# A change to a kernel

A Trainium2 kernel in Tile for eight cores. Each change is traced through the code before it is run; then its result is given, and at the end why.

## The inputs

From the reference program:

~~~python
kernel_name = 'mk_vit_tower_d1_tok_img1024_r4_5ddfb6'
~~~

The reference program's inputs, by name, type and shape, before any split over the cores:

~~~text
x: bfloat16 [128, 3, 224, 224]
L0_tok_W: bfloat16 [256, 768]
L0_tok_b: bfloat16 [256]
L0_attn_w_lqkv: bfloat16 [128, 384]
L0_attn_b_lqkv: bfloat16 [384]
L0_attn_w_gqkv: bfloat16 [128, 384]
L0_attn_b_gqkv: bfloat16 [384]
L0_attn_w_comp: bfloat16 [1024, 256]
L0_attn_b_comp: bfloat16 [256]
L0_attn_w_lproj: bfloat16 [128, 128]
L0_attn_b_lproj: bfloat16 [128]
L0_attn_w_gproj: bfloat16 [128, 128]
L0_attn_b_gproj: bfloat16 [128]
L0_attn_w_gate: bfloat16 [256, 2]
L0_attn_b_gate: bfloat16 [2]
L0_ffn_w_gate: bfloat16 [1024, 256]
L0_ffn_w_up: bfloat16 [1024, 256]
L0_ffn_w_down: bfloat16 [256, 1024]
~~~

## The kernel

This version passes the check below.

~~~python
import numpy as np
import ml_dtypes
import concourse.bass as bass
from concourse import mybir
from concourse.libnrt import (
    PhysicalAddress,
    get_dma_mask_from_physical,
    logical_to_physical_core_id,
)
F32 = mybir.dt.float32
BF16 = mybir.dt.bfloat16
FP16 = mybir.dt.float16
ACT = mybir.ActivationFunctionType
OP = mybir.AluOpType
AX = mybir.AxisListType.X
NIMG = 16
NTOK = 3136
NT = 25
BIG = -1.0e30
MAGIC = 1536.0
EPS_LN = 1e-5
def input_shard_spec():
    return {"x": (("core_a", "core_b", "hbm"), None, None, None)}
BOUNDS = {"l": (0, 32, 64, 96, 128, 160, 192, 193, 194, 195, 196), "g": (0, 25, 49, 74, 98, 123, 147, 172, 196)}
SELW = 240
SPLIT = {"l": (96, 128), "g": (98, 98)}
def _consts():
    n = np.arange(196)
    q, k = n[:, None], n[None, :]
    sel = np.zeros((128, SELW), np.float32)
    for g in range(4):
        for i in range(32):
            sel[32 * g + i, 104 + i] = 1.0
    bparts, boff = [sel], SELW
    kl = np.zeros((128, 128), np.float32)
    for g in range(4):
        for r in range(11):
            kl[r, 32 * g + 16 + r] = 1.0
    vm = np.ones((128, 4), np.float32)
    vm[0:60, 1] = 0.0
    hparts = [np.eye(128, dtype=np.float32), kl, vm]
    info = {}
    for name in ("l", "g"):
        bounds = BOUNDS[name]
        nblk = len(bounds) - 1
        blk = np.searchsorted(np.array(bounds), n, side="right") - 1
        qr = np.zeros((128, 196), np.float32)
        for i in range(nblk):
            qr[1 + i] = blk == i
        qr[32] = 1.0
        if name == "l":
            M = k > q
            BM = blk[None, :] > blk[:, None]
        else:
            img = n // 49
            diff = img[None, :] != img[:, None]
            M = diff | (k > q)
            BM = diff | (blk[None, :] > blk[:, None])
        kr = np.zeros((128, 196), np.float32)
        kr[0] = 1.0
        for i in range(nblk):
            kr[1 + i] = np.where(BM[bounds[i]], -30000.0, 0.0)
        hparts += [qr, kr]
        R = M & ~BM
        strips = []
        for swap in range(2):
            lst = []
            cut = bounds.index(SPLIT[name][swap])
            for rng in (range(0, cut), range(cut, nblk)):
                ent = []
                for b in rng:
                    lo, hi = bounds[b], bounds[b + 1]
                    if hi - lo == 1:
                        continue
                    blkm = R[lo:hi, lo:hi]
                    assert R[lo:hi].sum() == blkm.sum()
                    a = np.zeros((32, hi - lo), np.float32)
                    a[:hi - lo] = np.where(blkm.T if swap else blkm, BIG, 0.0)
                    bparts.append(np.tile(np.concatenate([a, a], axis=1), (4, 1)))
                    ent.append((lo, hi, boff))
                    boff += 2 * (hi - lo)
                lst.append(ent)
            strips.append(lst)
        info[name] = strips
    cb = np.concatenate(bparts, axis=1).astype(ml_dtypes.bfloat16)
    ch = np.concatenate(hparts, axis=1).astype(np.float16)
    return cb, ch, info
def kernel(tc, ins, outs):
    from contextlib import ExitStack
    with ExitStack() as es:
        _body(tc, ins, outs, es)
def _body(tc, ins, outs, es):
    from contextlib import ExitStack
    nc = tc.nc
    x = ins["x"]
    out = outs[0][:, :, :].rearrange("b n c -> (b n) c")
    V, S, G, P = nc.vector, nc.scalar, nc.gpsimd, nc.tensor
    pid = nc.sync.partition_id()
    cb, ch, minfo = _consts()
    cbd = nc.inline_tensor(cb, name="kconstb")
    chd = nc.inline_tensor(ch, name="kconsth")
    const = es.enter_context(tc.tile_pool(name="const", bufs=1))
    work = es.enter_context(tc.tile_pool(name="work", bufs=2))
    small = es.enter_context(tc.tile_pool(name="small", bufs=4))
    sc = es.enter_context(tc.tile_pool(name="sc", bufs=3, space=bass.MemoryType.PSUM))
    mm = es.enter_context(tc.tile_pool(name="mm", bufs=2, space=bass.MemoryType.PSUM))
    def mmt(dt=F32, n=512):
        return mm.tile([128, n], dt, name="mmt", tag="mm")
    def sct():
        return sc.tile([128, 2, 512], F32, name="sct", tag="sc")
    ctb = const.tile([128, cb.shape[1]], BF16, name="ctb")
    cth = const.tile([128, ch.shape[1]], FP16, name="cth")
    wraw = const.tile([128, 2, 768], BF16, name="wraw")
    nc.sync.dma_start(out=wraw[:], in_=ins["L0_tok_W"][:, :].rearrange("(n p) d -> p n d", p=128))
    nc.sync.dma_start(out=cth[:], in_=chd[:, :])
    sel = ctb[:, 0:SELW]
    ident16 = cth[:, 0:128]
    kl = cth[:, 128:256]
    qrow = {"l": cth[:, 260:456], "g": cth[:, 652:848]}
    krow = {"l": cth[:, 456:652], "g": cth[:, 848:1044]}
    vmask = const.tile([128, 2], F32, name="vmask")
    V.tensor_copy(out=vmask[:], in_=cth[:, 256:258])
    identb = const.tile([128, 128], BF16, name="identb")
    V.tensor_copy(out=identb[:], in_=ident16)
    ones = const.tile([128, 128], BF16, name="ones")
    V.memset(ones[:], 1.0)
    ones16 = const.tile([128, 128], FP16, name="ones16")
    V.memset(ones16[:], 1.0)
    onesf = const.tile([128, 128], F32, name="onesf")
    V.memset(onesf[:], 1.0)
    mhalf = const.tile([128, 4], F32, name="mhalf")
    V.memset(mhalf[:], -0.5)
    h = const.tile([128, NT, 256], F32, name="h")
    xT = const.tile([128, 2, NTOK], FP16, name="xT")
    OT = const.tile([128, NTOK], FP16, name="OT")
    OgT = const.tile([128, NTOK], FP16, name="OgT")
    segs = [(4 * k, min(4 * k + 4, NT)) for k in range(7)]
    SEGROWS = 20
    xes = ExitStack()
    xpool = xes.enter_context(tc.tile_pool(name="xpool", bufs=1))
    wtok = xpool.tile([128, 16, 256], BF16, name="wtok")
    NXB = 3
    xbufs = [xpool.tile([128, SEGROWS * 224], BF16, name=f"xs{k}") for k in range(NXB)]
    btok = small.tile([128, 2], BF16, name="btok")
    nc.sync.dma_start(out=btok[:], in_=ins["L0_tok_b"][:].rearrange("(n p) -> p n", p=128))
    def fill(k, p0, eng):
        t = xbufs[k]
        if eng is G:
            G.memset(t[p0:p0 + 32, :], 1.0)
        else:
            V.memset(t[p0:p0 + 32, :], 0.0)
            V.memset(t[p0:p0 + 32, :].rearrange("p (t j) -> p t j", j=16)[:, :, 0:1], 1.0)
    fill(0, 32, V)
    fill(0, 96, G)
    stg = xpool.tile([128, 8, 2, 2, 64], BF16, name="stg")
    G.memset(stg[:, :, :, :, 48:64], 0.0)
    def load_seg(s):
        t0, t1 = segs[s]
        xs = xbufs[s % NXB]
        base = []
        for half in range(2):
            a0, a1 = t0 + 2 * half, min(t0 + 2 * half + 2, t1)
            if a0 >= a1:
                continue
            r0, r1 = 128 * a0 // 14, -(-min(128 * a1, NTOK) // 14)
            base.append(14 * r0)
            r = r0
            while r < r1:
                b, nh = divmod(r, 14)
                e = min(r1, (b + 1) * 14)
                n = e - r
                for c in range(3):
                    src = x[b, c, :, :].rearrange("(nh i) w -> i nh w", i=16)[:, nh:nh + n, :]
                    d0 = (r - r0) * 224
                    p0 = 64 * half + 16 * c
                    nc.sync.dma_start(out=xs[p0:p0 + 16, d0:d0 + n * 224].rearrange("p (r w) -> p r w", w=224), in_=src)
                r = e
        return xs, base
    loads = {0: load_seg(0)}
    nc.sync.dma_start(out=ctb[:], in_=cbd[:, :])
    def prep_tok():
        for hf in range(2):
            for dup in range(2):
                for n in range(2):
                    src = wraw[:, n, :].rearrange("p (c j) -> p j c", j=16)[:, 8 * hf:8 * hf + 8, :]
                    V.tensor_copy(out=stg[:, :, n, dup, 0:48], in_=src)
            for dup in range(2):
                if hf == 0:
                    V.tensor_copy(out=stg[:, 0, :, dup, 48], in_=btok[:])
                else:
                    V.memset(stg[:, 0, :, dup, 48:49], 0.0)
            for j4 in range(2 * hf, 2 * hf + 2):
                ps = mmt(BF16, 1024)
                for jj in range(4):
                    for n in range(2):
                        P.transpose(ps[:, jj * 256 + n * 128:jj * 256 + n * 128 + 128], stg[:, 4 * (j4 % 2) + jj, n, :, :].rearrange("p s c -> p (s c)"), identb[:])
                psv = ps[:, :].rearrange("p (j o) -> p j o", j=4)
                S.copy(out=wtok[0:64, 4 * j4:4 * j4 + 4, :], in_=psv[0:64])
                V.tensor_copy(out=wtok[64:128, 4 * j4:4 * j4 + 4, :], in_=psv[64:128])
        fill(1, 32, V)
        fill(1, 96, G)
        fill(2, 32, V)
        fill(2, 96, G)
    def rstd_of(mv, nb, np_):
        rs = small.tile([128, 4], F32, name="rs")
        ve = small.tile([128, 4], F32, name="ve")
        G.tensor_scalar_add(ve[:np_, :nb], mv[:np_, :nb, 1], EPS_LN)
        G.tensor_tensor(out=rs[:np_, :nb], in0=ve[:np_, :nb], in1=mhalf[:np_, :nb], op=OP.pow)
        ng = small.tile([128, 4], F32, name="ng")
        G.tensor_scalar_mul(ng[:np_, :nb], mv[:np_, :nb, 0], -1.0)
        nm = small.tile([128, 4], F32, name="nm")
        G.tensor_tensor(out=nm[:np_, :nb], in0=ng[:np_, :nb], in1=rs[:np_, :nb], op=OP.mult)
        return rs, nm
    def tokw(i):
        return min(128, NTOK - 128 * i)
    seg_done = [False] * 7
    def seg_job(s):
        t0, t1 = segs[s]
        xs, base = loads[s]
        mv = small.tile([128, 4, 2], F32, name="mv1")
        ps = sct()
        nb = t1 - t0
        for q in range(min(2, nb)):
            for j in range(16):
                for half in range(2):
                    i = t0 + 2 * half + q
                    if i >= t1:
                        continue
                    w = tokw(i)
                    kk = 64
                    off = 16 * (128 * i - base[half])
                    p0 = 64 * half
                    lhs = xs[p0:p0 + kk, off:off + 16 * w].rearrange("p (t j) -> p t j", j=16)[:, :, j]
                    P.matmul(ps[:w, half, q * 256:(q + 1) * 256], lhs, wtok[p0:p0 + kk, j, :], start=(j == 0), stop=(j == 15))
                if j % 4 == 3 and j < 15:
                    yield
            if q == 0:
                yield
        yield
        if s + NXB < 7:
            loads[s + NXB] = load_seg(s + NXB)
        w0 = tokw(t0)
        for i in range(t0, t1):
            q, half = (i - t0) % 2, (i - t0) // 2
            st = small.tile([128, 6], F32, name="st")
            V.bn_stats(out=st[:w0, :], in_=ps[:w0, half, q * 256:(q + 1) * 256])
            V.bn_aggr(out=mv[:w0, i - t0, :], in_=st[:w0, :])
        if nb == 4:
            S.copy(out=h[:, t0:t1, :].rearrange("p (a q) c -> p a (q c)", a=2), in_=ps[:])
        else:
            S.copy(out=h[:w0, t0, :], in_=ps[:w0, 0, 0:256])
        rs, nm = rstd_of(mv, nb, w0)
        xns = []
        for i in range(t0, t1):
            w = tokw(i)
            xn = work.tile([128, 256], FP16, name="xn1", bufs=8)
            G.tensor_scalar(out=xn[:w, :], in0=h[:w, i, :], scalar1=rs[:w, i - t0:i - t0 + 1], scalar2=nm[:w, i - t0:i - t0 + 1], op0=OP.mult, op1=OP.add)
            xns.append(xn)
        for _ in range(8):
            yield
        pst = mmt(FP16, 1024)
        psv = pst[:].rearrange("p (c k) -> p c k", c=2)
        tot = 0
        for i in range(t0, t1):
            w = tokw(i)
            xn = xns[i - t0]
            for c in range(2):
                P.transpose(psv[:, c, tot:tot + w], xn[:w, c * 128:(c + 1) * 128], ident16[:w, :w])
            tot += w
        S.copy(out=xT[:, :, 128 * t0:128 * t0 + tot], in_=psv[:, :, :tot])
        seg_done[s] = True
        yield
    prep_tok()
    for s in range(1, NXB):
        loads[s] = load_seg(s)
    def attn_weights(wname, bname, tag):
        raw = const.tile([128, 384], BF16, name="raw" + tag)
        nc.sync.dma_start(out=raw[:], in_=ins[wname][:, :])
        wq = const.tile([128, 256], BF16, name="wq" + tag)
        wk = const.tile([128, 256], BF16, name="wk" + tag)
        V.memset(wq[:], 0.0)
        V.memset(wk[:], 0.0)
        v8 = lambda t: t.rearrange("p (h d) -> p h d", d=16)
        p8 = lambda t: t.rearrange("p (h d) -> p h d", d=32)[:, :, 0:16]
        V.tensor_scalar_mul(p8(wq[:]), v8(raw[:, 0:128]), 0.25)
        V.tensor_copy(out=p8(wk[:]), in_=v8(raw[:, 128:256]))
        br = const.tile([1, 384], BF16, name="br" + tag)
        nc.sync.dma_start(out=br[:], in_=ins[bname][:].unsqueeze(0))
        row = const.tile([1, 256], BF16, name="brow" + tag)
        V.memset(row[:], 0.0)
        V.tensor_scalar_mul(p8(row[:]), v8(br[:, 0:128]), 0.25)
        ps = mmt()
        P.matmul(ps[:, 0:1], br[:, 256:384], ones[0:1, 0:1], start=True, stop=True)
        bias = const.tile([128, 1], F32, name="bias" + tag)
        V.tensor_copy(out=bias[:], in_=ps[:, 0:1])
        klq = const.tile([128, 2, 128], FP16, name="klq" + tag)
        for t in range(2):
            V.tensor_copy(out=klq[:, t, :], in_=kl)
            V.tensor_copy(out=klq[32:33, t, :], in_=row[:, t * 128:(t + 1) * 128])
        return dict(wq=wq, wk=wk, wv=raw[:, 256:384], bv=bias[:, 0:1], klq=klq, qr=qrow[tag], kr=krow[tag], strips=minfo[tag])
    wl = attn_weights("L0_attn_w_lqkv", "L0_attn_b_lqkv", "l")
    wg_ = attn_weights("L0_attn_w_gqkv", "L0_attn_b_gqkv", "g")
    wcomp = const.tile([128, 8, 128], BF16, name="wcomp")
    nc.sync.dma_start(out=wcomp[:], in_=ins["L0_attn_w_comp"][:, 128:256].rearrange("(n p) c -> p n c", p=128))
    bcr = const.tile([1, 128], BF16, name="bcr")
    nc.sync.dma_start(out=bcr[:], in_=ins["L0_attn_b_comp"][128:256].unsqueeze(0))
    ps = mmt()
    P.matmul(ps[:, 0:1], bcr[:], ones[0:1, 0:1], start=True, stop=True)
    bcomp = const.tile([128, 1], F32, name="bcomp")
    V.tensor_copy(out=bcomp[:], in_=ps[:, 0:1])
    wgb = const.tile([128, 256, 2], BF16, name="wgb")
    nc.sync.dma_start(out=wgb[:], in_=ins["L0_attn_w_gate"][:, :].unsqueeze(0).to_broadcast([128, 256, 2]))
    wgd = const.tile([128, 256], F32, name="wgd")
    V.tensor_sub(out=wgd[:], in0=wgb[:, :, 0], in1=wgb[:, :, 1])
    bgb = const.tile([128, 2], BF16, name="bgb")
    nc.sync.dma_start(out=bgb[:], in_=ins["L0_attn_b_gate"][:].unsqueeze(0).to_broadcast([128, 2]))
    hbg = const.tile([128, 1], F32, name="hbg")
    V.tensor_sub(out=hbg[:], in0=bgb[:, 0:1], in1=bgb[:, 1:2])
    V.tensor_scalar_mul(hbg[:], hbg[:], 0.5)
    bm = const.tile([128, 257], FP16, name="bm")
    V.memset(bm[:], 0.0)
    brow = const.tile([1, 257], F32, name="browp")
    dlc = const.tile([1, 2], F32, name="dlc")
    def proj_weights(k, wname, bname, tag):
        wst = work.tile([128, 128], BF16, name="wst", bufs=1)
        nc.sync.dma_start(out=wst[:], in_=ins[wname][:, :])
        wp = const.tile([128, 129], FP16, name="wp" + tag)
        o0, fc = (1, 0) if k else (0, 128)
        wd = wgd[:, k * 128:(k + 1) * 128]
        V.tensor_copy(out=wp[:, o0:o0 + 128], in_=wst[:])
        tmp = work.tile([128, 128], F32, name="foldtmp")
        V.tensor_tensor(out=tmp[:], in0=wst[:], in1=wd, op=OP.mult)
        fs = small.tile([128, 1], F32, name="fs")
        V.tensor_reduce(out=fs[:], in_=tmp[:], axis=AX, op=OP.add)
        V.tensor_copy(out=wp[:, fc:fc + 1], in_=fs[:])
        bp = const.tile([1, 128], BF16, name="bp" + tag)
        nc.sync.dma_start(out=bp[:], in_=ins[bname][:].unsqueeze(0))
        V.tensor_copy(out=brow[:, k * 128:k * 128 + 128], in_=bp[:])
        tmp2 = work.tile([1, 128], F32, name="foldtmp2")
        V.tensor_tensor(out=tmp2[:], in0=bp[:], in1=wd[0:1, :], op=OP.mult)
        V.tensor_reduce(out=dlc[:, k:k + 1], in_=tmp2[:], axis=AX, op=OP.add)
        return wp
    wpl = proj_weights(0, "L0_attn_w_lproj", "L0_attn_b_lproj", "l")
    wpg = proj_weights(1, "L0_attn_w_gproj", "L0_attn_b_gproj", "g")
    V.tensor_tensor(out=brow[:, 256:257], in0=dlc[:, 0:1], in1=dlc[:, 1:2], op=OP.add)
    V.tensor_copy(out=bm[0:1, :], in_=brow[:])
    V.tensor_tensor(out=bm[32:33, :], in0=brow[:], in1=bm[0:1, :], op=OP.subtract)
    warmrow = const.tile([128, 512], BF16, name="warmrow")
    G.memset(warmrow[:], 0.0)
    TILE0 = (0, 68)
    vaugs = {"l": [], "g": []}
    pts_ = {"l": [], "g": []}
    mscs = []
    for kind, nbuf in (("l", 5), ("g", 2)):
        for b in range(nbuf):
            va = const.tile([128, 2, 8, 17], FP16, name=f"vaug{kind}{b}")
            G.memset(va[:], 1.0)
            if kind == "l":
                V.tensor_scalar_mul(va[:, 1, :, 16], va[:, 1, :, 16], vmask[:, 1:2])
            vaugs[kind].append(va)
    for kind, nbuf in (("l", 2), ("g", 1)):
        for b in range(nbuf):
            p0 = const.tile([128, 4, 2, 196], FP16, name=f"pt0{kind}{b}")
            p1 = const.tile([128, 4, 2, 128], FP16, name=f"pt1{kind}{b}")
            G.memset(p0[:], 1.0)
            G.memset(p1[:], 0.0 if kind == "l" else 1.0)
            pts_[kind].append((p0, p1))
    for b in range(3):
        mc = const.tile([128, 2, 2, 4, 32], FP16, name=f"msc{b}")
        G.memset(mc[:], 0.0)
        mscs.append(mc)
    pending = []
    def score_tile(lhs, rhs, r0, c0, ncol, strips, hp, post):
        sps = sct()
        mms = []
        first = True
        for lo, hi, off in strips:
            for gi in range(2):
                r = slice(32 * (2 * hp + gi), 32 * (2 * hp + gi) + 32)
                view = sps[:, gi, 0:2 * ncol].rearrange("p (t k) -> p t k", t=2)
                msk = ctb[r, off:off + 2 * (hi - lo)].rearrange("p (t k) -> p t k", t=2)
                mms.append((view[:, :, lo - c0:hi - c0], sel[r, 104 - (lo - r0):104 - (lo - r0) + 128], msk, first, False))
            first = False
        for t in range(2):
            for gi in range(2):
                r = slice(32 * (2 * hp + gi), 32 * (2 * hp + gi) + 32)
                mms.append((sps[:, gi, t * ncol:(t + 1) * ncol], lhs[r, t, r0:r0 + 128], rhs[r, t, c0:c0 + ncol], False, t == 1))
        pending.append((mms, lambda: post(sps)))
    def flush():
        k = 0
        while any(k < len(m) for m, _ in pending):
            for m, _ in pending:
                for o, l, r, st, sp in m[k:k + 2]:
                    P.matmul(o, l, r, start=st, stop=sp, skip_group_check=True)
            k += 2
        for _, post in pending:
            post()
        pending.clear()
    unit_done = {}
    def warm(ps, n):
        if n:
            P.matmul(ps[:, 0:n], identb[:], warmrow[:, 0:n], start=True, stop=True, skip_group_check=True)
    def unit_job(idx, key, src, w, OTd):
        glob = key[0] == "g"
        kd = key[0]
        kn_ = sum(u[0] == kd for u in units[:idx])
        va, msc = vaugs[kd][kn_ % len(vaugs[kd])], mscs[idx % 3]
        ptb = pts_[kd][kn_ % len(pts_[kd])]
        if glob:
            src = src()
        qps = mmt()
        warm(qps, 512)
        for t in range(2):
            P.matmul(qps[:, t * 196:(t + 1) * 196], w["wq"][:, t * 128:(t + 1) * 128], src, start=True, stop=False)
            P.matmul(qps[:, t * 196:(t + 1) * 196], w["klq"][:, t, :], w["qr"], start=False, stop=True)
        q0 = work.tile([128, 2, 196], FP16, name="q0", bufs=4)
        S.copy(out=q0[:], in_=qps[:, 0:392].rearrange("p (t n) -> p t n", t=2))
        kps = mmt()
        for t in range(2):
            P.matmul(kps[:, t * 196:(t + 1) * 196], w["wk"][:, t * 128:(t + 1) * 128], src, start=True, stop=False)
            P.matmul(kps[:, t * 196:(t + 1) * 196], kl, w["kr"], start=False, stop=True)
        kT = work.tile([128, 2, 196], FP16, name="kT", bufs=5)
        S.copy(out=kT[:], in_=kps[:, 0:392].rearrange("p (t n) -> p t n", t=2))
        yield
        yield
        vps = mmt()
        for ki in range(2):
            P.matmul(vps[:, ki * 128:(ki + 1) * 128], src[:, TILE0[ki]:TILE0[ki] + 128], w["wv"], start=True, stop=True)
        vv = vps[:, 0:256].rearrange("p (k h d) -> p k h d", k=2, d=16)
        if glob:
            S.copy(out=va[:, :, :, 0:16], in_=vv)
        else:
            S.copy(out=va[:, 0, :, 0:16], in_=vv[:, 0])
            S.activation(out=va[:, 1, :, 0:16], in_=vv[:, 1], func=ACT.Copy, scale=vmask[:, 1:2])
        yield
        yield
        sq, split = SPLIT[kd]
        for qi in range(2):
            ko, kn = (98 * qi, 98) if glob else (0, (sq, 196)[qi])
            for hp in range(2):
                hs = 1 - hp
                def rowmax(sps, qi=qi, hs=hs, kn=kn):
                    V.tensor_reduce(
                        out=msc[:, qi, :, 2 * hs:2 * hs + 2, 16].rearrange("p t g -> p g t"),
                        in_=sps[:, :, 0:2 * kn].rearrange("p g (t k) -> p g t k", t=2),
                        axis=AX, op=OP.max, negate=True)
                score_tile(q0, kT, TILE0[qi], ko, kn, w["strips"][0][qi], hs, rowmax)
                yield
        yield
        yield
        mps = mmt()
        warm(mps, 512)
        P.matmul(mps[:, 0:392], ident16, q0[:].rearrange("p t n -> p (t n)"), start=True, stop=False, skip_group_check=True)
        for qi in range(2):
            for t in range(2):
                m0, m1 = ((0, sq), (sq, 196))[qi]
                P.matmul(mps[:, t * 196 + m0:t * 196 + m1], msc[:, qi, t, :, :].rearrange("p g d -> p (g d)"), ident16[:, m0 - TILE0[qi]:m1 - TILE0[qi]], start=False, stop=True, skip_group_check=True)
        qa = work.tile([128, 2, 196], FP16, name="qa", bufs=3)
        S.copy(out=qa[:], in_=mps[:, 0:392].rearrange("p (t n) -> p t n", t=2))
        yield
        yield
        for ki in range(2):
            qo, qn, po = ((0, split if glob else 196, 0), (split, 196 - split, split - 68))[ki]
            for hp in range(2):
                def expo(sps, ki=ki, hp=hp, po=po, qn=qn):
                    S.activation(out=ptb[ki][:, 2 * hp:2 * hp + 2, :, po:po + qn], in_=sps[:, :, 0:2 * qn].rearrange("p g (t k) -> p g t k", t=2), func=ACT.Exp)
                score_tile(kT, qa, TILE0[ki], qo, qn, w["strips"][1][ki], hp, expo)
                yield
        yield
        pv = mmt()
        first = True
        for qi in range(2):
            for ki in range(qi + 1):
                if glob and ki != qi:
                    continue
                p0 = TILE0[qi] if ki == 0 else 0
                for hd in range(8):
                    t, g = hd // 4, hd % 4
                    P.matmul(pv[:, qi * 136 + hd * 17:qi * 136 + hd * 17 + 17], ptb[ki][:, g, t, p0:p0 + 128], va[:, ki, hd, :], start=first, stop=True, skip_group_check=True)
                    first = False
        on = work.tile([128, 16, 16], FP16, name="on")
        rc = small.tile([128, 16], F32, name="rc")
        pvv = pv[:, 0:272].rearrange("p (h d) -> p h d", d=17)
        V.reciprocal(out=rc[:], in_=pvv[:, :, 16])
        V.tensor_tensor(out=on[:], in0=pvv[:, :, 0:16], in1=rc[:].unsqueeze(2).to_broadcast([128, 16, 16]), op=OP.mult)
        yield
        yield
        ops = mmt()
        for qi in range(2):
            a0, a1 = ((0, split), (split - 68, 128))[qi]
            P.matmul(ops[:, TILE0[qi] + a0:TILE0[qi] + a1], on[:, 8 * qi:8 * qi + 8, :].rearrange("p h d -> p (h d)"), ident16[:, a0:a1], start=True, stop=True)
        if not glob:
            S.activation(out=OTd, in_=ops[:, 0:196], func=ACT.Identity, bias=w["bv"])
        else:
            S.activation(out=OTd.rearrange("p (k r) -> p k r", r=4), in_=ops[:, 0:196].unsqueeze(2).to_broadcast([128, 196, 4]), func=ACT.Identity, bias=w["bv"])
        for _ in range(2):
            yield
        unit_done[key] = True
        yield
    sw = const.tile([128, 3], F32, name="sw")
    scl = const.tile([128, NT, 2], F32, name="scl")
    wgT = const.tile([128, 2, 1024], BF16, name="wgT")
    wuT = const.tile([128, 2, 1024], BF16, name="wuT")
    wdT = const.tile([128, 8, 256], BF16, name="wdT")
    fspec = [("L0_ffn_w_gate", 256, 1024, wgT), ("L0_ffn_w_up", 256, 1024, wuT), ("L0_ffn_w_down", 1024, 256, wdT)]
    fraws = []
    def ffn_loads():
        for name, kin, kout, dst in fspec[len(fraws):len(fraws) + 2]:
            nr = kout // 128
            raw = work.tile([128, 2048], BF16, name="fraw", bufs=2)
            nc.sync.dma_start(out=raw[:].rearrange("p (n f) -> p n f", n=nr), in_=ins[name][:, :].rearrange("(n p) f -> p n f", p=128))
            fraws.append(raw)
    def ffn_weight_job():
        for k, (name, kin, kout, dst) in enumerate(fspec):
            nr = kout // 128
            nf = kin // 128
            raw = fraws[k]
            asum = small.tile([128, 2], F32, name="asum")
            for hf in range(2):
                V.tensor_reduce(out=asum[:, hf:hf + 1], in_=raw[:, hf * 1024:(hf + 1) * 1024], axis=AX, op=OP.add, apply_absolute_value=True)
                yield
            ps = mmt()
            P.matmul(ps[:, 0:2], onesf[:], asum[:], start=True, stop=True)
            tot = small.tile([128, 1], F32, name="atot")
            V.tensor_reduce(out=tot[:], in_=ps[:, 0:2], axis=AX, op=OP.add)
            V.tensor_scalar(out=sw[:, k:k + 1], in0=tot[:], scalar1=1.0 / (kin * kout), scalar2=1e-5, op0=OP.mult, op1=OP.max)
            inv = small.tile([128, 1], F32, name="winv")
            V.reciprocal(out=inv[:], in_=sw[:, k:k + 1])
            V.tensor_scalar_mul(sw[:, k:k + 1], sw[:, k:k + 1], 1.0 / 127.0)
            q = work.tile([128, 2048], FP16, name="fq", bufs=1)
            V.tensor_scalar(out=q[:], in0=raw[:], scalar1=inv[:], scalar2=MAGIC, op0=OP.mult, op1=OP.add)
            yield
            V.tensor_scalar(out=q[:], in0=q[:], scalar1=MAGIC + 1.0, scalar2=MAGIC - 1.0, op0=OP.min, op1=OP.max)
            yield
            if k == 0:
                ffn_loads()
            qv = q[:].rearrange("p (n f) -> p n f", n=nr)
            nn = min(8, nr)
            fw = 8 // nn
            for f0 in range(0, nf, fw):
                pt = mmt(FP16, 1024)
                for ff in range(fw):
                    for n in range(nn):
                        P.transpose(pt[:, (ff * nn + n) * 128:(ff * nn + n + 1) * 128], qv[:, n, (f0 + ff) * 128:(f0 + ff + 1) * 128], ident16)
                    if ff % 2 == 1 or nn == 8:
                        yield
                S.activation(out=dst[:, f0:f0 + fw, :], in_=pt[:, :].rearrange("p (f o) -> p f o", f=fw), func=ACT.Copy, bias=-MAGIC)
                yield
    xes2 = {}
    def late_pool():
        if not xes2:
            xes.close()
            late = es.enter_context(tc.tile_pool(name="late", bufs=2, reuse_waits="tile"))
            xes2["late"] = late
            xes2["osb"] = late.tile([128, NT, 256], BF16, name="osb", bufs=1)
        return xes2["late"]
    xqT = const.tile([128, 2, NTOK], BF16, name="xqT")
    batches = [list(range(4 * k, min(4 * k + 4, NT))) for k in range(7)]
    def project_job(bi):
        batch = batches[bi]
        nb = len(batch)
        i0 = batch[0]
        w = tokw(i0)
        pg = mmt()
        pp = sct()
        for i in batch:
            k = i - i0
            tl = slice(128 * i, 128 * i + w)
            P.matmul(pg[:w, k:k + 1], ones16[:, :w], bm[:, 256:257], start=(k == 0), stop=False, skip_group_check=True)
            P.matmul(pg[:w, k:k + 1], OT[:, tl], wpl[:, 128:129], start=False, stop=False, skip_group_check=True)
            P.matmul(pg[:w, k:k + 1], OgT[:, tl], wpg[:, 0:1], start=False, stop=True, skip_group_check=True)
        for i in batch:
            k = i - i0
            tl = slice(128 * i, 128 * i + w)
            o = pp[:w, k // 2, (k % 2) * 256:(k % 2) * 256 + 256]
            P.matmul(o, ones16[:, :w], bm[:, 0:256], start=(k % 2 == 0), stop=False, skip_group_check=True)
            P.matmul(o[:, 0:128], OT[:, tl], wpl[:, 0:128], start=False, stop=False, skip_group_check=True)
            P.matmul(o[:, 128:256], OgT[:, tl], wpg[:, 1:129], start=False, stop=True, skip_group_check=True)
        yield
        th = small.tile([128, 4], F32, name="th")
        S.activation(out=th[:w, :nb], in_=pg[:w, 0:nb], func=ACT.Tanh, scale=0.5, bias=hbg[:w, :])
        g = small.tile([128, 4, 2], F32, name="gates")
        V.tensor_scalar(out=g[:w, :nb, 0], in0=th[:w, :nb], scalar1=0.5, scalar2=0.5, op0=OP.mult, op1=OP.add)
        V.tensor_scalar(out=g[:w, :nb, 1], in0=th[:w, :nb], scalar1=-0.5, scalar2=0.5, op0=OP.mult, op1=OP.add)
        gp = work.tile([128, 4, 2, 128], F32, name="gp", bufs=2)
        V.tensor_tensor(out=gp[:w, :nb, :, :], in0=pp[:w, :, :].rearrange("p a (b c d) -> p (a b) c d", b=2, c=2)[:, :nb], in1=g[:w, :nb, :].unsqueeze(3).to_broadcast([w, nb, 2, 128]), op=OP.mult)
        for k in range(nb):
            G.tensor_tensor(out=h[:w, i0 + k, :], in0=h[:w, i0 + k, :], in1=gp[:w, k, :, :].rearrange("p c d -> p (c d)"), op=OP.add)
        yield
        yield
        yield
        yield
        mv = small.tile([128, 4, 2], F32, name="mv2")
        for i in batch:
            st = small.tile([128, 6], F32, name="st")
            V.bn_stats(out=st[:w, :], in_=h[:w, i, :])
            V.bn_aggr(out=mv[:w, i - i0, :], in_=st[:w, :])
            yield
        rs, nm = rstd_of(mv, nb, w)
        xn = work.tile([128, 4, 256], F32, name="xn2", bufs=1)
        for i in batch:
            k = i - i0
            G.tensor_scalar(out=xn[:w, k, :], in0=h[:w, i, :], scalar1=rs[:w, k:k + 1], scalar2=nm[:w, k:k + 1], op0=OP.mult, op1=OP.add)
            yield
        yield
        mx = small.tile([128, 4], F32, name="mx")
        for k in range(nb):
            V.tensor_reduce(out=mx[:w, k:k + 1], in_=xn[:w, k, :], axis=AX, op=OP.max, apply_absolute_value=True)
        V.tensor_scalar_max(mx[:w, :nb], mx[:w, :nb], 1e-5)
        V.tensor_scalar_mul(scl[:w, i0:i0 + nb, 0], mx[:w, :nb], sw[:w, 0:1])
        V.tensor_scalar_mul(scl[:w, i0:i0 + nb, 1], mx[:w, :nb], sw[:w, 1:2])
        ra = small.tile([128, 4], F32, name="ra")
        V.reciprocal(out=ra[:w, :nb], in_=mx[:w, :nb])
        V.tensor_scalar_mul(ra[:w, :nb], ra[:w, :nb], 127.0)
        yield
        xqs = []
        for i in batch:
            k = i - i0
            xq = work.tile([128, 256], FP16, name="xq", bufs=8)
            G.tensor_scalar(out=xq[:w, :], in0=xn[:w, k, :], scalar1=ra[:w, k:k + 1], scalar2=MAGIC, op0=OP.mult, op1=OP.add)
            xqs.append(xq)
            yield
        yield
        yield
        ps = mmt(FP16, 1024)
        psv = ps[:].rearrange("p (c k) -> p c k", c=2)
        for k in range(nb):
            for c in range(2):
                P.transpose(psv[:, c, k * 128:k * 128 + w], xqs[k][:w, c * 128:(c + 1) * 128], ident16[:w, :w])
        tot = 128 * (nb - 1) + w
        S.activation(out=xqT[:, :, 128 * i0:128 * i0 + tot], in_=psv[:, :, :tot], func=ACT.Copy, bias=-MAGIC)
        yield
    cTs = {}
    def comp_job(gI):
        cps = mmt()
        n = 0
        for r in range(4):
            for c in range(2):
                rhs = xT[:, c, 784 * gI:784 * gI + 784].rearrange("p (t r) -> p t r", r=4)[:, :, r]
                P.matmul(cps[:, 0:196], wcomp[:, 2 * r + c, :], rhs, start=(n == 0), stop=(n == 7))
                n += 1
            if r == 1:
                yield
        cT = work.tile([128, 196], FP16, name="cT")
        S.activation(out=cT[:], in_=cps[:, 0:196], func=ACT.Identity, bias=bcomp[:])
        cTs[gI] = cT
        yield
    units = []
    for gI, at in enumerate((2, 1, 0, 0)):
        grp = [("l", b) for b in range(max(2, 4 * gI), 4 * gI + 4)]
        units += grp[:at] + [("g", gI)] + grp[at:]
    units += [("l", 0), ("l", 1)]
    porder = [1, 2, 3, 4, 5, 6, 0]
    forder = [1, 2, 3, 4, 5, 0, 6]
    def tokens_ready(n):
        return all(seg_done[s] for s in range(7) if 512 * s < n)
    ffn_loads()
    jobs = [seg_job(0)]
    wjob = False
    nseg, nunit, nproj = 1, 0, 0
    USTART = 0
    slot = 0
    last_seg, last_unit, last_proj = 0, -4, -99
    ms = tc.manual_schedule(engines={mybir.EngineType.DVE, mybir.EngineType.PE})
    ms.__enter__()
    first_region = True
    while True:
        if nseg < 7 and slot - last_seg >= 8:
            jobs.append(seg_job(nseg))
            nseg += 1
            last_seg = slot
        if first_region and nseg >= 7 and all(seg_done):
            ms.__exit__(None, None, None)
            ms = tc.manual_schedule(engines={mybir.EngineType.DVE})
            ms.__enter__()
            first_region = False
        if nseg >= 5 and not wjob:
            jobs.append(ffn_weight_job())
            wjob = True
        if nunit < len(units) and slot - last_unit >= 4 and slot >= USTART:
            kind, k = units[nunit]
            need = 196 * (k + 1) if kind == "l" else 784 * (k + 1)
            if tokens_ready(need):
                if kind == "l":
                    jobs.append(unit_job(nunit, units[nunit], xT[:, 0, 196 * k:196 * k + 196], wl, OT[:, 196 * k:196 * k + 196]))
                    nxt = units[nunit + 1] if nunit + 1 < len(units) else ("l", 0)
                    if nxt[0] == "g" and tokens_ready(784 * (nxt[1] + 1)):
                        jobs.append(comp_job(nxt[1]))
                else:
                    if k not in cTs:
                        for _ in comp_job(k):
                            pass
                    jobs.append(unit_job(nunit, units[nunit], (lambda k=k: cTs[k][:]), wg_, OgT[:, 784 * k:784 * k + 784]))
                nunit += 1
                last_unit = slot
        if nproj < 7 and slot - last_proj >= (8 if nunit < len(units) else 2):
            bi = porder[nproj]
            a, n = 512 * bi, min(512 * (bi + 1), NTOK)
            if all(("l", b) in unit_done for b in range(16) if 196 * b < n and 196 * (b + 1) > a) and all(("g", gI) in unit_done for gI in range(4) if 784 * gI < n and 784 * (gI + 1) > a):
                jobs.append(project_job(bi))
                nproj += 1
                last_proj = slot
        if not jobs:
            if nunit == len(units) and nproj == 7:
                break
        for j in list(jobs):
            try:
                next(j)
            except StopIteration:
                jobs.remove(j)
        flush()
        slot += 1
    ms.__exit__(None, None, None)
    late = late_pool()
    osb = xes2["osb"]
    gath = nc.dram_tensor("gath", [8, NTOK, 256], BF16)
    def ffn(i):
        w = tokw(i)
        gu = late.tile([128, 1024], BF16, name="gu")
        for half in range(2):
            ps = sct()
            for k in range(2):
                lhs = xqT[:, k, 128 * i:128 * i + w]
                P.matmul(ps[:w, 0, :], lhs, wgT[:, k, half * 512:(half + 1) * 512], start=(k == 0), stop=(k == 1))
                P.matmul(ps[:w, 1, :], lhs, wuT[:, k, half * 512:(half + 1) * 512], start=(k == 0), stop=(k == 1))
            gt = late.tile([128, 512], BF16, name="gt")
            S.activation(out=gt[:w, :], in_=ps[:w, 0, :], func=ACT.Silu, scale=scl[:w, i, 0:1])
            V.scalar_tensor_tensor(out=gu[:w, half * 512:(half + 1) * 512], in0=ps[:w, 1, :], scalar=scl[:w, i, 1:2], in1=gt[:w, :], op0=OP.mult, op1=OP.mult)
        m = small.tile([128, 1], F32, name="m2")
        V.tensor_reduce(out=m[:w, :], in_=gu[:w, :], axis=AX, op=OP.max, apply_absolute_value=True)
        V.tensor_scalar_max(m[:w, :], m[:w, :], 1e-5)
        r = small.tile([128, 1], F32, name="r2")
        V.reciprocal(out=r[:w, :], in_=m[:w, :])
        V.tensor_scalar_mul(r[:w, :], r[:w, :], 127.0)
        sd = small.tile([128, 1], F32, name="sd")
        V.tensor_scalar_mul(sd[:w, :], m[:w, :], sw[:w, 2:3])
        q = late.tile([128, 1024], FP16, name="q2")
        G.tensor_scalar(out=q[:w, :], in0=gu[:w, :], scalar1=r[:w, :], scalar2=MAGIC, op0=OP.mult, op1=OP.add)
        tp = mmt(FP16, 1024)
        tpv = tp[:].rearrange("p (k n) -> p k n", k=8)
        for k in range(8):
            P.transpose(tpv[:, k, :w], q[:w, k * 128:(k + 1) * 128], ident16[:w, :w])
        qT = late.tile([128, 8, 128], BF16, name="qT")
        S.activation(out=qT[:, :, :w], in_=tpv[:, :, :w], func=ACT.Copy, bias=-MAGIC)
        dps = mmt()
        for k in range(8):
            P.matmul(dps[:w, 0:256], qT[:, k, :w], wdT[:, k, :], start=(k == 0), stop=(k == 7))
        V.scalar_tensor_tensor(out=osb[:w, i, :], in0=dps[:w, 0:256], scalar=sd[:w, :], in1=h[:w, i, :], op0=OP.mult, op1=OP.add)
    gview = gath[:, :, :]
    with tc.collective(replica_groups=[list(range(8))], shared_outs=[gview], sems=7) as cc:
        for fi, bi in enumerate(forder):
            batch = batches[bi]
            for i in batch:
                ffn(i)
            i0, nb = batch[0], len(batch)
            k0 = 128 * i0
            n = 128 * (nb - 1) + tokw(batch[-1])
            pp = min(n, 128)
            srcb = osb[:pp, i0:i0 + nb, :]
            nc.sync.dma_start(out=out[k0:k0 + n, :].rearrange("(t p) f -> p t f", p=pp), in_=srcb)
            for arm in tc.SwitchCoreId([mybir.EngineType.Pool], n=128):
                rank = arm.logical % 8
                me = logical_to_physical_core_id(arm.logical, arm.node_id_4, trn_type="TRN2")
                tgt = logical_to_physical_core_id(arm.logical - rank, arm.node_id_4, trn_type="TRN2")
                if rank == 0:
                    if fi == 0:
                        cc.wait_entry_barrier(synchronizes=[gview])
                    tot = 0
                    for r in range(1, 8):
                        pr = logical_to_physical_core_id(arm.logical + r, arm.node_id_4, trn_type="TRN2")
                        tot += bin(get_dma_mask_from_physical(pr, me)).count("1")
                    cc.wait_inc(cc.sems[bi], tot, acquire=[gview[:, k0:k0 + n, :]])
                else:
                    pa = PhysicalAddress.from_phys(tgt)
                    cc.remote_dma(
                        gview[rank, k0:k0 + n, :].rearrange("(t p) f -> p t f", p=pp), srcb,
                        remote_sem=cc.sems[bi], pid=pa.pnc, routing_id=pa.rid,
                        dma_engine_mask=get_dma_mask_from_physical(me, tgt))
            ov = out.rearrange("(r k) f -> r k f", r=8)
            with tc.If(pid == 0):
                nc.sync.dma_start(out=ov[1:8, k0:k0 + n, :], in_=gview[1:8, k0:k0 + n, :])
~~~

## The check

Each version is built for the chip and then run in the instruction-level simulator with its race detector on. The run must end, and the outputs must be finite and agree with the reference within bounds. A version can fail by a data race, a semaphore race, a deadlock, NaN or inf, wrong values, a read of memory that it has not written, or a refusal by the build. The simulator fills memory that was never written with NaN and refuses most reads of bytes that still belong to an earlier tile. Tile gives a tile its slot at its first write; tiles of one tag take their slots in the order in which the code first writes them, while other ready work may be reordered; a deadlock over slots is found when the kernel is built.

## Change 1, to the kernel above

~~~diff
--- before.py
+++ after.py
@@ -556,6 +556,7 @@
         return xes2["late"]
     xqT = const.tile([128, 2, NTOK], BF16, name="xqT")
     batches = [list(range(4 * k, min(4 * k + 4, NT))) for k in range(7)]
+    proj_done = set()
     def project_job(bi):
         batch = batches[bi]
         nb = len(batch)
@@ -629,6 +630,7 @@
                 P.transpose(psv[:, c, k * 128:k * 128 + w], xqs[k][:w, c * 128:(c + 1) * 128], ident16[:w, :w])
         tot = 128 * (nb - 1) + w
         S.activation(out=xqT[:, :, 128 * i0:128 * i0 + tot], in_=psv[:, :, :tot], func=ACT.Copy, bias=-MAGIC)
+        proj_done.add(bi)
         yield
     cTs = {}
     def comp_job(gI):
@@ -700,9 +702,6 @@
                 jobs.append(project_job(bi))
                 nproj += 1
                 last_proj = slot
-        if not jobs:
-            if nunit == len(units) and nproj == 7:
-                break
         for j in list(jobs):
             try:
                 next(j)
@@ -710,11 +709,14 @@
                 jobs.remove(j)
         flush()
         slot += 1
+        assert slot < 2000
+        if nunit == len(units) and slot >= last_unit + 16:
+            break
     ms.__exit__(None, None, None)
     late = late_pool()
     osb = xes2["osb"]
     gath = nc.dram_tensor("gath", [8, NTOK, 256], BF16)
-    def ffn(i):
+    def ffn_job(i):
         w = tokw(i)
         gu = late.tile([128, 1024], BF16, name="gu")
         for half in range(2):
@@ -726,6 +728,7 @@
             gt = late.tile([128, 512], BF16, name="gt")
             S.activation(out=gt[:w, :], in_=ps[:w, 0, :], func=ACT.Silu, scale=scl[:w, i, 0:1])
             V.scalar_tensor_tensor(out=gu[:w, half * 512:(half + 1) * 512], in0=ps[:w, 1, :], scalar=scl[:w, i, 1:2], in1=gt[:w, :], op0=OP.mult, op1=OP.mult)
+            yield
         m = small.tile([128, 1], F32, name="m2")
         V.tensor_reduce(out=m[:w, :], in_=gu[:w, :], axis=AX, op=OP.max, apply_absolute_value=True)
         V.tensor_scalar_max(m[:w, :], m[:w, :], 1e-5)
@@ -736,22 +739,26 @@
         V.tensor_scalar_mul(sd[:w, :], m[:w, :], sw[:w, 2:3])
         q = late.tile([128, 1024], FP16, name="q2")
         G.tensor_scalar(out=q[:w, :], in0=gu[:w, :], scalar1=r[:w, :], scalar2=MAGIC, op0=OP.mult, op1=OP.add)
+        yield
+        yield
         tp = mmt(FP16, 1024)
         tpv = tp[:].rearrange("p (k n) -> p k n", k=8)
         for k in range(8):
             P.transpose(tpv[:, k, :w], q[:w, k * 128:(k + 1) * 128], ident16[:w, :w])
         qT = late.tile([128, 8, 128], BF16, name="qT")
         S.activation(out=qT[:, :, :w], in_=tpv[:, :, :w], func=ACT.Copy, bias=-MAGIC)
+        yield
         dps = mmt()
         for k in range(8):
             P.matmul(dps[:w, 0:256], qT[:, k, :w], wdT[:, k, :], start=(k == 0), stop=(k == 7))
         V.scalar_tensor_tensor(out=osb[:w, i, :], in0=dps[:w, 0:256], scalar=sd[:w, :], in1=h[:w, i, :], op0=OP.mult, op1=OP.add)
+        ffn_done.add(i)
+        yield
+    ffn_done = set()
     gview = gath[:, :, :]
     with tc.collective(replica_groups=[list(range(8))], shared_outs=[gview], sems=7) as cc:
-        for fi, bi in enumerate(forder):
+        def send(fi, bi):
             batch = batches[bi]
-            for i in batch:
-                ffn(i)
             i0, nb = batch[0], len(batch)
             k0 = 128 * i0
             n = 128 * (nb - 1) + tokw(batch[-1])
@@ -779,3 +786,31 @@
             ov = out.rearrange("(r k) f -> r k f", r=8)
             with tc.If(pid == 0):
                 nc.sync.dma_start(out=ov[1:8, k0:k0 + n, :], in_=gview[1:8, k0:k0 + n, :])
+        tiles = [(fi, bi, i) for fi, bi in enumerate(forder) for i in batches[bi]]
+        nffn = nsent = 0
+        last_ffn = -9
+        while True:
+            if nproj < 7 and slot - last_proj >= 6:
+                bi = porder[nproj]
+                a, n = 512 * bi, min(512 * (bi + 1), NTOK)
+                if all(("l", b) in unit_done for b in range(16) if 196 * b < n and 196 * (b + 1) > a):
+                    jobs.insert(0, project_job(bi))
+                    nproj += 1
+                    last_proj = slot
+            if nffn < len(tiles) and slot - last_ffn >= 3 and tiles[nffn][1] in proj_done:
+                jobs.append(ffn_job(tiles[nffn][2]))
+                nffn += 1
+                last_ffn = slot
+            for j in list(jobs):
+                try:
+                    next(j)
+                except StopIteration:
+                    jobs.remove(j)
+            flush()
+            while nsent < len(forder) and all(i in ffn_done for i in batches[forder[nsent]]):
+                send(nsent, forder[nsent])
+                nsent += 1
+            slot += 1
+            assert slot < 2000
+            if nsent == len(forder):
+                break
~~~

### Trace

**Step 1. The hunks in order.**
- `proj_done` set is added. `project_job` adds `bi` after tracing the `xqT` write.
- The first loop's exit (`not jobs` and all projects started) becomes `nunit == len(units) and slot >= last_unit + 16`, so jobs stay in flight.
- `ffn(i)` becomes generator `ffn_job(i)` with yields after each half, two after `q`, one after `qT` and one at the end. Tags touched: `gu`, `gt`, `q2`, `qT` (bufs 2), `m2`, `r2`, `sd` (bufs 4), PSUM `sc` (3) and `mm` (2).
- The per-batch body becomes `send(fi, bi)`, touching `osb`, `gview`, `cc.sems[bi]`.
- A second loop inside the collective starts projects (spacing 6, no "g" test), starts ffn jobs (spacing 3), steps all jobs and sends.

**Step 2. Are the units finished where they are read?** Yields in `unit_job`: 2, 2, 4, 2, 2, 4, 1, 2, 2. That is 21 before `unit_done[key] = True`, so a unit started at slot T is marked at T+21. The list is l2 l3 g0 l4 g1 l5 l6 l7 g2 l8..l11 g3 l12..l15 l0 l1, 20 units. Let T be the start of l1. The loop breaks after slot T+15, leaving l0 (started T-4 or earlier) and l1 unfinished. Both stay in `jobs` and continue from slot T+16.

**Step 3. Does the dropped "g" test let a project read unwritten `OgT`?** g3 is six units before l1 and starts at T-24 or earlier, so it is marked by T-3. The other g units precede it. Every `OgT` column is therefore traced before slot T+16. The first loop keeps its own "g" test. Batch 0 still waits for l0, l1 and l2. The missing term changes nothing here.

**Step 4. Project timing.** Batch 5 needs l15, which starts at T-8 and is marked at T+13. `project_job(5)` starts at T+14, batch 6 at T+20 (spacing 6), batch 0 at T+26 with l1 marked at T+21. Four-tile jobs: `th` and `gp` at 1, bn at 5..8, xn at 9..12, `mx`/`ra` at 14, xq at 15..18, `xqT` at 21. Batch 6 has one tile: xn at 6, xq at 9, `xqT` at 12.

**Step 5. Does ffn read anything early?** It starts only when `tiles[nffn][1] in proj_done`. `proj_done.add(bi)` follows `S.activation(out=xqT...)`, and `scl` and `h` were written earlier in the same generator. Tile dependencies then apply. For weights, `ffn_weight_job` has 8+8+10 = 26 yields and starts at `nseg >= 5`, long before l1, so `wgT`, `wuT`, `wdT` and `sw` are complete. Batch 0 is marked at T+47; its ffn turn comes after 20 tiles, at T+16+60 = T+76. Nothing stalls, and `slot < 2000` holds.

**Step 6. The late pool.** `late_pool()` closes `xpool` while unit and project jobs live. They use `const`, `work`, `small` and PSUM. Of the jobs, only `seg_job` touches `wtok`, `xs` or `stg`, and all segments are done before g3 and l15 start. `reuse_waits="tile"` covers the reused bytes. Tile sizes are unchanged.

**Step 7. Slots of the ffn tags.** Job A runs `gu` at 0 and 1, `q`, `sd` at 2, `tp`, `qT` at 4, `dps` at 5. Job B is three slots behind. `gu` of A is last read at 2, and B writes at 3. `q2` of A is read at 4, and B writes at 5. `sd` lives 2..5 with four buffers. `qT` lives 4..5. All are within bufs 2. No ffn job holds PSUM across a yield. Here nothing circular can form.

**Step 8. PSUM with projects interleaved.** `pg` (mm) and `pp` (sc) are held over one yield. Other mm tiles recycle through the second slot; `ps` and `dps` are read in the slot that writes them. For sc, `pp` plus two others fit three. Two projects never both hold `pp`, being at least 2 apart. PE is outside the manual region here, and `th` needs `pg` and a `th` buffer. No cycle.

**Step 9. Single-buffer `xn2` across a send.** `xn` has bufs=1. Batch 6 writes xn at T+26, while batch 5 reads its own with `mx` at T+28 and xq at T+29..T+32. So batch 6's G write waits for G ops traced later. Those depend on nothing of batch 6: `ra` needs batch 5's xn, and xq has 8 buffers. G is not in a manual region, and DVE's manual region ended at T+15, so reordering resolves it. The old loop, at spacing 2, had the same inversion.

Now the new element: batch 1's ffn jobs start at T+16, 19, 22, 25 and finish at T+30, so `send(0, 1)` is traced at T+30. xq2 and xq3 of batch 5 (T+31, T+32) come after the `SwitchCoreId` on Pool, while batch 6's xn write precedes it. Is the switch a wall? What is stated for conditional blocks is that their contents form a discrete unit that cannot be interleaved; no ban on outside work passing around the unit is stated. The switch needs `osb` of batch 1 only, so it can come before batch 6's write. The printed code shows no cycle, but this is the place where an unseen scheduling barrier would become a build deadlock.

**Step 10. The sends and semaphores.** `while nsent < len(forder) and all(...)` issues in `forder` order, each once, so `fi == 0` meets the entry barrier once and each `cc.sems[bi]` is used once. Rank 0's Pool waits for peers, and peers' sends do not depend on rank 0's later Pool work. `srcb` covers tiles in `ffn_done`, and later `osb` writes touch other columns. The exit `nsent == len(forder)` implies all 25 ffn jobs passed their last instruction; only empty generator tails remain.

**Step 11. PSUM collisions and ordering on engines.** The Trainium skill's PSUM page says two engines on one bank and quadrant collide. Each tile owns whole banks here and its accesses are ordered by dependency, so interleaving adds no unguarded pair. Moving DVE out of manual mode adds no cross-instruction state: `bn_stats` and `bn_aggr` pass data through `st`.

**Step 12. Names.** `late`, `osb`, `ffn_done` and `slot` exist before use; `send` rebinds only local names. `ffn_job` takes `i` as its argument. Operands are unchanged.

**Step 13. Weighing.** No wrong read, count or semaphore fault turned up. The riskiest new access is batch 6's `xn2` write ahead of readers traced behind a Pool switch. It closes because those readers need nothing from it and G may be reordered. The forecast is a pass, with a build deadlock as the main residual.

Verdict before the run: it passes the check (chance of passing: 73 in 100).

### Result

The version deadlocked.

~~~text
concourse.bass_interp.DeadlockException: Deadlock detected!
Tile xn2_5062 (needed by I-5063, InstTensorScalarPtr from kernel.py::604) is waiting for a slot of tag 'xn2' (without tag= or offset=, a tile's tag is its name) of pool 'work' (bufs=1); all of that tag's slots are held by xn2_4970.
Tile q2_5482 (needed by I-5483, InstTensorScalarPtr from kernel.py::741) is waiting for a slot of tag 'q2' (without tag= or offset=, a tile's tag is its name) of pool 'late' (bufs=2); all of that tag's slots are held by q2_5196, q2_5410.
Tile sct_5753 (needed by I-5754, InstMatmult from kernel.py::726) is waiting for a slot of tag 'sc' of pool 'sc' (bufs=3); all of that tag's slots are held by sct_5546, sct_5567, sct_5732.
Tile gt_5737 (needed by I-5738, InstActivation from kernel.py::729) is waiting for a slot of tag 'gt' (without tag= or offset=, a tile's tag is its name) of pool 'late' (bufs=2); all of that tag's slots are held by gt_5551, gt_5572.
Tile gu_5545 (needed by I-5553, InstTensorScalarPtr from kernel.py::730) is waiting for a slot of tag 'gu' (without tag= or offset=, a tile's tag is its name) of pool 'late' (bufs=2); all of that tag's slots are held by gu_5415, gu_5485.
If the tiles on a line above must be live at the same time, raise bufs= for their tag or give some of them another tag.
Core 0, ins I-5126, InstTensorReduce from kernel.py::609 deadlocked waiting for instruction I-5063, InstTensorScalarPtr from kernel.py::604 to complete in instruction I-5126
Core 0, ins I-5127, InstTensorScalarPtr from kernel.py::610 deadlocked waiting for instruction I-5126, InstTensorReduce from kernel.py::609 to complete in instruction I-5127
Core 0, ins I-5128, InstTensorScalarPtr from kernel.py::611 deadlocked waiting for instruction I-5127, InstTensorScalarPtr from kernel.py::610 to complete in instruction I-5128
[cut]
~~~

## Trying a fix

Step 9's residual is the fault: I-5126 and I-5127 are one reduce then `tensor_scalar_max`, hence one-tile batch 6. Its xn2_5062 needs xn2_4970, batch 5's, whose last `xq` reads follow the Pool switch. Spacing 13 orders T+18 before T'+6 without new SBUF; the remaining waits likely cascade.

~~~diff
--- before.py
+++ after.py
@@ -791,5 +791,5 @@
         last_ffn = -9
         while True:
-            if nproj < 7 and slot - last_proj >= 6:
+            if nproj < 7 and slot - last_proj >= 13:
                 bi = porder[nproj]
                 a, n = 512 * bi, min(512 * (bi + 1), NTOK)
~~~

With batch 4 starting at T+6, batches 5, 6 and 0 start at T+19, T+32 and T+45. Batch 5 last reads `xn` at T+37 and batch 6 writes at T+38, so no `xn2` reuse is inverted across a send. Batch 0 is marked at T+66, before its ffn turn at T+76. No bytes are added. The residual risk is another scheduling wall or a fault hidden behind the first. Chance of passing: 83 in 100.

The patched version passed the check.

The pass confirms the pair and the cure, though the patched version was not run on a chip. It does not confirm the Pool switch's part: batch 5's last two `xq` reads do follow it, but tag order alone closes the cycle. "Spacing 13 orders T+18 before T'+6" counts from project starts, not from l1. By count 10 suffices. The start times given in the try are wrong: batch 5 starts in the first loop, whose spacing of 2 the patch leaves alone, so it still starts at T+14. Batches 6 and 0 then start at T+27 and T+40. Batch 5 last reads `xn` at T+32, batch 6 writes its own at T+33, and batch 0 is marked at T+61. The overlap of the `xn`-to-`xq` stretches of batches 5 and 6 is given up.

## Why change 1 failed

The tag order closes a cycle between batches 5 and 6, with T the slot where l1 starts.

`xn` (bufs=1) is first written for batch 5 at T+23 and for batch 6 at T+26. Batch 6 has one tile and skips six yields, so its `mx` comes at T+28 and its `xq` at T+29, the slots of batch 5's `mx` and first `xq`. `jobs.insert(0, project_job(bi))` puts batch 6 first in both.

The deciding rule, settled for Tile, is that tiles of one tag are first written in code order. Batch 5's `mx` and `xq` stand behind batch 6's, which need batch 6's `xn`. That needs the slot which batch 5 frees only once its own `mx` and `xq` have read it.

Before the change batch 6 started at T+16 and led batch 5 in `xn`, `mx` and `xq` alike, so these three tags agreed. In the patched version batch 5 leads in all three.

On a chip. The build stops while the instructions are being ordered, so no program exists and nothing reaches a chip.

The trace in hindsight. Step 9 went wrong. It found the right buffer, then closed it with "Those depend on nothing of batch 6". It considered data and the count of `xq` buffers, and never compared the first-write order of `mx` and `xq` with that of `xn2`. Free slots do not lift that order.

Step 4 already had the numbers: batch 6 from T+20 with `xq` at +9 is T+29, equal to batch 5's T+14+15. It omitted batch 6's `mx` at +8, and no step applied `insert(0, ...)` to break the ties.

"The old loop, at spacing 2, had the same inversion" is no support. The old loop did trace an `xn` write before the last reads of the tile it replaces, with the batches' roles swapped, but its tag order was consistent: `xn` T+22 against T+23, `mx` T+24 against T+28, `xq` T+25 against T+29, batch 6 first each time.

Step 13 repeated the false closure. The Pool switch that it feared, and that the try took up, is not needed for the cycle. Step 10's "Rank 0's Pool waits for peers" holds only of the entry barrier at `fi == 0`: `cc.wait_inc` here only declares the count and holds no engine, and rank 0's later accesses to the acquired part of `gview` wait for it. Steps 2, 3, 5 and 7 recount correctly.

To carry over. When generator jobs of unequal length are re-spaced or inserted at the front, list the first writes of every shared tag for each overlapping pair. If a bufs=1 tile goes A then B while a tag whose first writes read it goes B then A, the slots deadlock however many buffers the second tag has.
